# A change to a kernel

A Trainium2 kernel in raw Bass. Each change is traced through the code before it is run; then its result is given, and at the end why.

## The inputs

The reference program's inputs, by name, type and shape:

~~~text
x: float32 [32, 64, 256]
ctx_2048: float32 [32, 64, 256]
mask_BxS2_bf1: bool [32, 64]
L0_xattn_ln1_w: float32 [256]
L0_xattn_ln1_b: float32 [256]
L0_xattn_q_w: float32 [256, 256]
L0_xattn_q_b: float32 [256]
L0_xattn_k_w: float32 [256, 256]
L0_xattn_k_b: float32 [256]
L0_xattn_v_w: float32 [256, 256]
L0_xattn_v_b: float32 [256]
L0_xattn_cproj_w: float32 [256, 256]
L0_xattn_cproj_b: float32 [256]
L0_xattn_ln2_w: float32 [256]
L0_xattn_ln2_b: float32 [256]
L0_xattn_fc_w: float32 [256, 1024]
L0_xattn_fc_b: float32 [1024]
L0_xattn_proj_w: float32 [1024, 256]
L0_xattn_proj_b: float32 [256]
~~~

## The kernel

This version passes the check below. Parts that the changes do not touch are left out, as marked.

~~~python
from contextlib import ExitStack
import numpy as np
import concourse.bass as bass
from concourse import mybir
F32 = mybir.dt.float32
F32R = mybir.dt.float32r
BF16 = mybir.dt.bfloat16
U8 = mybir.dt.uint8
ALU = mybir.AluOpType
ACT = mybir.ActivationFunctionType
AX = mybir.AxisListType
P = 128
B, S, D, H = 32, 64, 256, 16
HD = D // H
INNER = 4 * D
N = B * S
KC = D // P
MB = INNER // P
GT = 256
TT = GT // P
G = N // GT
BG = GT // S
HP = H // 2
EPS = 1e-5
SCALE = 1.0 / float(np.sqrt(np.float32(HD)))
MASKED = -(2.0 ** 100)
PARTS = 3
Q_SLOTS = (0, 0, 0, 1, 1, 2)
K_SLOTS = (0, 1, 2, 0, 1, 0)
MASK_ROW = HD * len(Q_SLOTS)
LOADS_Q = len(Q_SLOTS)
LOADS_K = len(K_SLOTS) + 1
FC_CHUNKS = MB // 2
LOOPED = False
PAIR_OF_ONES = float(np.array([0x3F803F80], np.uint32).view(np.float32)[0])
COLS = {"ln1_w": 0, "ln1_b": 2, "q_b": 4, "k_b": 6, "v_b": 8, "ln2_w": 10, "ln2_b": 12, "fc_b": 14}
N_COLS = 14 + MB
def head_pos(h):
    return (h % 8) * 2 + h // 8
class Group:
    def __init__(self, j, c):
        self.j, self.c = j, c
        self.slot = c % 2
    def count(self, per_group, k=0):
        const = per_group * self.c + k
        if isinstance(self.j, int):
            return 2 * per_group * self.j + const
        return self.j * (2 * per_group) + const
    def loads(self, per_load, before=0):
        const = per_load * (self.c // 2 + 1 - before)
        if isinstance(self.j, int):
            return per_load * self.j + const
        return self.j * per_load + const
    def start(self):
        return self.count(GT)
def wait(eng, sem, value):
    if isinstance(value, int) and value <= 0:
        return
    eng.wait_ge(sem, value)
def build(nc, x, ctx_t, mask, cols, cproj_b, proj_b, q_w, k_w, v_w, cproj_w, fc_w, proj_w, out):
# ... lines 61 to 64 left out
    with ExitStack() as stack:
        def sb(name, shape, dt=F32):
            return stack.enter_context(nc.sbuf_tensor(name, shape, dt))
        def psum(name, shape, dt=F32):
            return stack.enter_context(nc.psum_tensor(name, shape, dt))
        def sem(name):
            return stack.enter_context(nc.semaphore(name))
        names = ("q", "k", "v", "c")
        w_raw = {n: sb(f"w_raw_{n}", [P, KC, D]) for n in names}
        w_hi = {n: sb(f"w_hi_{n}", [P, KC, D], F32R) for n in names}
        w_lo = {n: sb(f"w_lo_{n}", [P, KC, D], F32R) for n in names}
        fc_raw = sb("fc_raw", [P, KC, INNER])
        fc_hi = sb("fc_hi", [P, KC, INNER], F32R)
        fc_lo = sb("fc_lo", [P, KC, INNER], F32R)
        proj_raw = sb("proj_raw", [P, MB, D])
        proj_hi = sb("proj_hi", [P, MB, D], F32R)
        proj_lo = sb("proj_lo", [P, MB, D], F32R)
        col = sb("col", [P, N_COLS])
# ... lines 83 to 110 left out
        q_stack = [sb(f"q_stack{s}", [P, H, GT], BF16) for s in range(2)]
        k_stack = [sb(f"k_stack{s}", [P, H, GT], BF16) for s in range(2)]
        v_bd = [sb(f"v_bd{s}", [P, BG, HP, 2, HD]) for s in range(2)]
# ... lines 114 to 140 left out
        bank5 = psum("bank5", [P, 2, 256])
        bank6 = psum("bank6", [P, 2, 256])
        bank7 = psum("bank7", [P, 2, KC, P])
        n_t_ps = bank4[0:PARTS * H, 0, 0:P]
        fc_bank = [bank4, bank5, bank4, bank5]
        w_loaded = {n: sem(f"w_loaded_{n}") for n in ("q", "k", "v", "c", "fc", "proj")}
# ... lines 147 to 159 left out
        stacks_set = [sem(f"stacks_set{s}") for s in range(2)]
        v_zeroed = sem("v_zeroed")
        mask_ready = sem("mask_ready")
        vb_repeated = sem("vb_repeated")
        w_high = sem("w_high")
        w_split = sem("w_split")
        bias_summed = sem("bias_summed")
        bias_ready = sem("bias_ready")
# ... lines 168 to 182 left out
        q_second = sem("q_second")
# ... lines 184 to 202 left out
        var1_made = sem("var1_made")
        z_made = sem("z_made")
        k_left = sem("k_left")
        q_left = sem("q_left")
# ... lines 207 to 216 left out
        rs1_made = sem("rs1_made")
# ... lines 218 to 221 left out
        q_third = sem("q_third")
        o_split = sem("o_split")
        block = stack.enter_context(nc.Block())
        def set_stack(eng, s, stacks, word):
            eng.memset(stacks[s][MASK_ROW:P, :, :].rearrange("p h t -> p (h t)").bitcast(F32), word) \
               .then_inc(stacks_set[s], 1)
        def first_full(c):
            return c.c == 0 and isinstance(c.j, int)
        def mlp_out(t, last):
            return bank7[:, 0, :, :].rearrange("p k t -> p (k t)") if t and last else bank6[:, t, :]
        def run_steps(eng, first_step, step, first=3, last=G - 2):
            first_step(Group(0, 0))
            step(Group(0, 1), Group(0, 0), None)
            for i in range(1, first):
                step(Group(0, i + 1), Group(0, i), Group(0, i - 1))
            if LOOPED:
                with eng.Fori(0, (last - first + 1) // 2) as j:
                    for c in range(2):
                        step(Group(j, c + first + 1), Group(j, c + first), Group(j, c + first - 1))
            else:
                for i in range(first, last + 1):
                    step(Group(0, i + 1), Group(0, i), Group(0, i - 1))
            for i in range(last + 1, G + 1):
                step(Group(0, i + 1) if i + 1 < G else None, Group(0, i) if i < G else None, Group(0, i - 1))
        @block.sync
        def _(sp):
            def stack_up(g, name, slots, stacks, stacked, made):
                for k in range(PARTS):
                    sp.wait_ge(made[k], g.count(1, 1))
                    for n in range(len(slots)):
                        if slots[n] == k:
                            sp.dma_start(stacks[g.slot][HD * n:HD * (n + 1), :, :]
                                         .rearrange("r (h m) t -> r h (m t)", m=KC),
                                         part[name, k][:].rearrange("p m t -> p (m t)")) \
                              .then_inc(stacked[g.slot], 16)
            def stack_mask(g):
                sp.dma_start(k_stack[g.slot][MASK_ROW:MASK_ROW + 1, :, :],
                             mask_row[0:1, bass.ds(g.start(), GT)].unsqueeze(1).broadcast_to([1, H, GT])) \
                  .then_inc(k_stacked[g.slot], 16)
            def stack_k(g):
                stack_up(g, "k", K_SLOTS, k_stack, k_stacked, (k_lead, k_second, k_third))
            def stack_q(g):
                stack_up(g, "q", Q_SLOTS, q_stack, q_stacked, (q_lead, q_second, q_third))
            def first_step(a):
                stack_k(a)
                sp.wait_ge(stacks_set[0], 1)
                sp.wait_ge(mask_ready, 1)
                stack_mask(a)
                stack_q(a)
            def step(a, b, c, ahead=True):
                if a is not None:
                    if c is None:
                        sp.wait_ge(stacks_set[1], 2)
                    wait(sp, shifted, a.count(4, -4))
                    stack_mask(a)
                    stack_k(a)
                    stack_q(a)
                    if ahead:
                        load_x(Group(a.j, a.c + 1))
                        load_ctx(Group(a.j, a.c + 1))
                if c is not None and b is not None:
                    sp.wait_ge(y_made, c.count(1, 1))
                    sp.dma_start(out_rows[:, bass.ds(c.count(TT), TT), :], y[c.slot][:]).then_inc(stored[c.slot], 16)
                if b is None:
                    for t in range(TT):
                        sp.wait_ge(y_made, c.count(1, 1 + t))
                        sp.dma_start(out_rows[:, c.count(TT, t), :], y[c.slot][:, t, :]).then_inc(stored[c.slot], 16)
            def load_x(g):
                wait(sp, z_made, g.count(1, -1))
                wait(sp, xb_made, g.count(1, -1))
                sp.dma_start(x_in[g.slot][:], x_rows[:, bass.ds(g.count(TT), TT), :]).then_inc(x_loaded[g.slot], 16)
            def load_ctx(g):
                wait(sp, ctx_split, g.count(1, -1))
                sp.dma_start(ctx_in[g.slot][:],
                             ctx_v[:, :, bass.ds(g.start(), GT)]).then_inc(ctx_loaded[g.slot], 16)
            def load_w(name, dst, w):
                sp.dma_start(dst[:], w.rearrange("(k p) n -> p k n", p=P)).then_inc(w_loaded[name], 16)
# ... lines 299 to 327 left out
        def _(pool):
            gp = nc.gpsimd
            gp.memset(ident[:], 0.0).then_inc(idents_zeroed, 1)
            gp.memset(ident_b[:], 0.0).then_inc(idents_zeroed, 1)
            gp.memset(power[:], -0.5)
            pool.wait_ge(idents_zeroed, 2)
            for t in (ident, ident_b):
                gp.affine_select(out=t[:], in_=t[:], compare_op=ALU.not_equal, fill=1.0, base=0,
                                 pattern=[[-1, P]], channel_multiplier=1).then_inc(idents_ready, 1)
            def set_select():
                gp.memset(select[:], 0.0).then_inc(select_set, 1)
                for k in range(PARTS):
                    pool.wait_ge(select_set, 1 + k)
                    gp.affine_select(out=select[:], in_=select[:], compare_op=ALU.not_equal, fill=1.0, base=-H * k,
                                     pattern=[[-2, HP], [-1, 2], [0, S]], channel_multiplier=1) \
                      .then_inc(select_set, 1)
            def rest_of_ctx(a):
                pool.wait_ge(ctx_loaded[a.slot], a.loads(16))
                wait(pool, v_made, a.count(1))
                pool.wait_ge(ctx_high, a.count(1, 1))
                gp.tensor_tensor(ctx_lo[:], ctx_in[a.slot][:], ctx_hi[:].bitcast(F32),
                                 ALU.subtract).then_inc(ctx_split, 1)
            def scale_1(a):
                pool.wait_ge(var1_made, a.count(1, 1))
                wait(pool, z_made, a.count(1))
                gp.tensor_tensor(rs1[:], ve1[:], power[:], ALU.pow).then_inc(rs1_made, 1)
            def x_and_bias(a):
                pool.wait_ge(x_loaded[a.slot], a.loads(16))
                wait(pool, hid_made, a.count(2, -2))
                gp.tensor_tensor(xb[a.slot][:], x_in[a.slot][:],
                                 c_bias[:].unsqueeze(1).broadcast_to([P, TT, D]), ALU.add).then_inc(xb_made, 1)
            def first_step(a):
                pool.wait_ge(idents_ready, 2)
                scale_1(a)
                for s in range(2):
                    gp.memset(v_bd[s][:], 0.0).then_inc(v_zeroed, 1)
                third(a, "k", k_second, k_stacked, 16 * LOADS_K, k_third)
                pool.wait_ge(bias_ready, 2)
                x_and_bias(a)
                third(a, "q", q_second, q_stacked, 16 * LOADS_Q, q_third)
                set_select()
            def step(a, b, c):
                if a is not None:
                    rest_of_ctx(a)
                    scale_1(a)
                if c is not None and b is not None:
                    row_scale(c, 1)
                    keep_hidden(c, 1)
                if a is not None:
                    third(a, "k", k_second, k_stacked, 16 * LOADS_K, k_third)
                    x_and_bias(a)
                if b is not None:
                    rest_of_o(b, 0)
                if a is not None:
                    third(a, "q", q_second, q_stacked, 16 * LOADS_Q, q_third)
                if b is not None:
                    rest_of_o(b, 1)
                    row_scale(b, 0)
                    keep_hidden(b, 0)
                if b is not None and a is None:
                    row_scale(b, 1)
                    keep_hidden(b, 1)
            def third(g, n, second, stacked, per_load, made):
                pool.wait_ge(second, g.count(1, 1))
                before = Group(g.j, g.c - 1)
                if not (isinstance(g.j, int) and g.c == 0):
                    wait(pool, stacked[before.slot], before.loads(per_load))
                gp.tensor_tensor(part[n, 2][:], rest[n][:], part[n, 1][:], ALU.subtract).then_inc(made, 1)
            def row_scale(g, p):
                pool.wait_ge(var2_made, g.count(2, p + 1))
                gp.tensor_tensor(rs2[:, p:p + 1], ve2[:, p:p + 1], power[:, 0:1], ALU.pow).then_inc(rs2_made, 1)
            def keep_hidden(g, p):
                pool.wait_ge(hid_made, g.count(2, p + 1))
                if p == 0:
                    wait(pool, y_made, g.count(1, -1))
                gp.tensor_tensor(hb[g.slot][:, p, :], hid[:, p, :], pb_rows[:], ALU.add).then_inc(hb_made, 1)
            def rest_of_o(g, p):
                pool.wait_ge(o_high, g.count(2, p + 1))
                wait(pool, projected, g.count(2, p))
                gp.tensor_tensor(o_lo[:], o[:], o_hi[:].bitcast(F32), ALU.subtract).then_inc(o_split, 1)
            run_steps(pool, first_step, step)
        @block.scalar
        def _(act):
            sc = nc.scalar
            def fetch_table(func):
                sc.activation(table_scratch[:], power[0:1, 0:1], func)
            def lead(g, n, made, bank, bias, stacked, per_load, first):
                act.wait_ge(made, g.count(1, 1))
                before = Group(g.j, g.c - 1)
                if not (isinstance(g.j, int) and g.c == 0):
                    wait(act, stacked[before.slot], before.loads(per_load))
                for m in range(KC):
                    last = sc.activation(part[n, 0][:, m, :], bank[:, m, :], ACT.Identity, bias=bias[:, m:m + 1])
                last.then_inc(first, 1)
            def second(g, n, left, made):
                act.wait_ge(left, g.count(1, 1))
                sc.copy(part[n, 1][:], rest[n][:]).then_inc(made, 1)
            def keep_maxima(g, p):
                act.wait_ge(n_turned, g.count(2, p + 1))
                wait(act, shifted, g.count(4, 2 * p))
                sc.copy(n_t[:], n_t_ps).then_inc(n_kept, 1)
            def exp(g, p):
                wait(act, weighed, g.count(2, p - 1))
                for s in range(2):
                    act.wait_ge(shifted, g.count(4, 2 * p + s + 1))
                    sc.activation(probs[p][:, 4 * s:4 * s + 4, :, :],
                                  scores[:, s, :].rearrange("p (h b q) -> p h b q", h=4, b=2),
                                  ACT.Exp, scale=SCALE).then_inc(exped, 1)
            def o_lead(g, p):
                act.wait_ge(o_made, g.count(2, p + 1))
                wait(act, projected, g.count(2, p))
                sc.copy(o_hi[:], o[:]).then_inc(o_high, 1)
            def chunk(g, m):
                act.wait_ge(fc_made, g.count(4, m + 1))
                for h in range(2):
                    last = sc.activation(gelu[:, 2 * m + h, :], fc_bank[m][:, h, :], ACT.Gelu_apprx_tanh,
                                         bias=fc_bias[:, 2 * m + h:2 * m + h + 1])
                last.then_inc(gelued, 1)
            def high(dst, src, count):
                sc.copy(dst[:], src[:]).then_inc(count, 1)
            def high_of_ctx(a):
                act.wait_ge(ctx_loaded[a.slot], a.loads(16))
                wait(act, v_made, a.count(1))
                high(ctx_hi, ctx_in[a.slot], ctx_high)
            def keep_even_v(a, zeroed=False):
                act.wait_ge(v_made, a.count(1, 1))
                if zeroed:
                    act.wait_ge(v_zeroed, 2)
                wait(act, weighed, a.count(2, -2))
                for par in range(2):
                    last = sc.copy(
                        v_bd[a.slot][S * par:S * par + S, :, :, par, :]
                        .rearrange("p (t b) h d -> p t b h d", b=2)[:, :, 0, :, :],
                        bank6[0:S, :, :].rearrange("p t (h w d) -> p t h w d", w=2, d=HD)[:, :, :, par, :])
                last.then_inc(v_even_kept, 1)
            def high_of_z(a):
                act.wait_ge(z_turned, a.count(1, 1))
                wait(act, q_made, a.count(1))
                high(z_hi, bank1, z_high)
            def lead_k(a):
                lead(a, "k", k_made, bank0, col[:, COLS["k_b"]:COLS["k_b"] + KC], k_stacked, 16 * LOADS_K, k_lead)
            def lead_q(a):
                lead(a, "q", q_made, bank1, q_bias, q_stacked, 16 * LOADS_Q, q_lead)
            def first_step(a):
                act.wait_ge(w_loaded["k"], 16)
                high(w_hi["k"], w_raw["k"], w_high)
                high_of_ctx(a)
                act.wait_ge(w_loaded["q"], 16)
                act.wait_ge(col_loaded, 16)
                for k in range(KC):
                    w1 = col[:, COLS["ln1_w"] + k:COLS["ln1_w"] + k + 1]
                    last = sc.activation(w_hi["q"][:, k, :], w_raw["q"][:, k, :], ACT.Copy, scale=w1)
                last.then_inc(w_high, 1)
                act.wait_ge(w_loaded["v"], 16)
                high(w_hi["v"], w_raw["v"], w_high)
                lead_k(a)
                high_of_z(a)
                second(a, "k", k_left, k_second)
                act.wait_ge(bias_ready, 1)
                lead_q(a)
                second(a, "q", q_left, q_second)
                keep_even_v(a, zeroed=True)
                act.wait_ge(w_loaded["c"], 16)
                high(w_hi["c"], w_raw["c"], w_high)
                act.wait_ge(w_loaded["fc"], 16)
                for k in range(KC):
                    w2 = col[:, COLS["ln2_w"] + k:COLS["ln2_w"] + k + 1]
                    sc.activation(fc_hi[:, k, :], fc_raw[:, k, :], ACT.Copy, scale=w2).then_inc(w_high, 1)
                act.wait_ge(idents_ready, 2)
            def step(a, b, c):
                if a is not None:
                    high_of_ctx(a)
                if b is not None:
                    fetch_table(ACT.Exp)
                if a is not None:
                    lead_k(a)
                if b is not None:
                    keep_maxima(b, 0)
                if b is not None:
                    exp(b, 0)
                if a is not None:
                    high_of_z(a)
                    second(a, "k", k_left, k_second)
                if b is not None:
                    keep_maxima(b, 1)
                if c is not None:
                    act.wait_ge(z2_turned, c.count(1, 1))
                    wait(act, fc_made, c.count(4))
                    high(z2_hi, bank0, z2_high)
                if b is not None:
                    exp(b, 1)
                if c is not None:
                    fetch_table(ACT.Gelu_apprx_tanh)
                if a is not None:
                    keep_even_v(a, zeroed=c is None)
                    lead_q(a)
                    second(a, "q", q_left, q_second)
                if b is not None:
                    o_lead(b, 0)
                if c is not None:
                    if c.c == 0 and isinstance(c.j, int):
                        act.wait_ge(bias_ready, 3)
                    chunk(c, 0)
                    chunk(c, 1)
                    chunk(c, 2)
                if b is not None:
                    o_lead(b, 1)
                if c is not None:
                    chunk(c, 3)
                if b is not None and c is None:
                    act.wait_ge(w_loaded["proj"], 16)
                    high(proj_hi, proj_raw, w_high)
            run_steps(act, first_step, step)
        @block.vector
        def _(dve):
            ve = nc.vector
            def rest_of_w(name, count):
                dve.wait_ge(w_high, count)
                ve.tensor_tensor(w_lo[name][:], w_raw[name][:], w_hi[name][:].bitcast(F32),
                                 ALU.subtract).then_inc(w_split, 1)
            def carry_wait():
                ve.memset(wait_carrier[:], 0.0)
            def maxima(g, p):
                dve.wait_ge(scored, g.count(2, p + 1))
                ve.reduce_max(mx[:], scores[:, :, :].rearrange("p s (h k) -> p (s h) k", k=S),
                              AX.X).then_inc(maxed, 1)
                dve.wait_ge(maxed, g.count(2, p + 1))
                wait(dve, n_turned, g.count(2, p))
                ve.tensor_scalar(n_parts[:, 0, :], mx[:], -1.0, None, ALU.mult).then_inc(n_lead, 1)
                dve.wait_ge(n_lead, g.count(2, p + 1))
                ve.scalar_tensor_tensor(n_rest[:], mx[:], -1.0, n_parts[:, 0, :],
                                        ALU.mult, ALU.subtract).then_inc(n_left, 1)
                dve.wait_ge(n_left, g.count(2, p + 1))
                ve.tensor_copy(n_parts[:, 1, :], n_rest[:]).then_inc(n_second, 1)
                dve.wait_ge(n_second, g.count(2, p + 1))
                ve.tensor_tensor(n_parts[:, 2, :], n_rest[:], n_parts[:, 1, :], ALU.subtract).then_inc(n_split, 1)
            def hidden(g, p):
                bank = (bank1, bank5)[p]
# ... lines 566 to 576 left out
            def normal2(g, p):
                dve.wait_ge(rs2_made, g.count(2, p + 1))
                wait(dve, z2_turned, g.count(1))
                ve.tensor_scalar(z2[:, p, :], hid[:, p, :], mv2[:, p, 0:1], rs2[:, p:p + 1],
                                 ALU.subtract, ALU.mult).then_inc(z2_made, 1)
            def left(g, n, lead, bank, bias, second, rest_made):
                dve.wait_ge(lead, g.count(1, 1))
                wait(dve, second, g.count(1))
                for m in range(KC):
                    last = ve.scalar_tensor_tensor(rest[n][:, m, :], bank[:, m, :], bias[:, m:m + 1],
                                                   part[n, 0][:, m, :], ALU.add, ALU.subtract)
                last.then_inc(rest_made, 1)
            def outputs(g, p):
                dve.wait_ge(weighed, g.count(2, p + 1))
                ve.reciprocal(recip[:], bank7[:, 1, :, :]).then_inc(recip_made, 1)
                dve.wait_ge(recip_made, g.count(2, p + 1))
                wait(dve, o_split, g.count(2, p))
                ve.tensor_tensor(o[:], bank7[:, 0, :, :], recip[:], ALU.mult).then_inc(o_made, 1)
            def parts_of(g, m):
                dve.wait_ge(gelued, g.count(4, m + 1))
                wait(dve, mlp_made, g.count(1))
                ve.tensor_copy(g_hi[:, 2 * m:2 * m + 2, :], gelu[:, 2 * m:2 * m + 2, :]).then_inc(g_high, 1)
                dve.wait_ge(g_high, g.count(4, m + 1))
                ve.tensor_tensor(g_lo[:, 2 * m:2 * m + 2, :], gelu[:, 2 * m:2 * m + 2, :],
                                 g_hi[:, 2 * m:2 * m + 2, :].bitcast(F32), ALU.subtract).then_inc(g_split, 1)
            def stats1(a):
                dve.wait_ge(x_loaded[a.slot], a.loads(16))
                for t in range(TT):
                    last = ve.bn_stats(st1[:, t, :], x_in[a.slot][:, t, :])
                last.then_inc(st1_made, 1)
            def variance1(a):
                dve.wait_ge(st1_made, a.count(1, 1))
                carry_wait()
                for t in range(TT):
                    last = ve.bn_aggr(mv1[:, t, :], st1[:, t, :])
                last.then_inc(mv1_made, 1)
                dve.wait_ge(mv1_made, a.count(1, 1))
                ve.tensor_scalar(ve1[:], mv1[:, :, 1], EPS, None, ALU.add).then_inc(var1_made, 1)
            def normal1(a):
                dve.wait_ge(rs1_made, a.count(1, 1))
                wait(dve, z_turned, a.count(1))
                for t in range(TT):
                    last = ve.tensor_scalar(z[:, t, :], x_in[a.slot][:, t, :], mv1[:, t, 0:1], rs1[:, t:t + 1],
                                            ALU.subtract, ALU.mult)
                last.then_inc(z_made, 1)
            def left_k(a):
                left(a, "k", k_lead, bank0, col[:, COLS["k_b"]:COLS["k_b"] + KC], k_third, k_left)
            def left_q(a):
                left(a, "q", q_lead, bank1, q_bias, q_third, q_left)
            def keep_odd_v(a):
                dve.wait_ge(v_made, a.count(1, 1))
                wait(dve, weighed, a.count(2, -2))
                for par in range(2):
                    last = ve.tensor_copy(
                        v_bd[a.slot][S * par:S * par + S, :, :, par, :]
                        .rearrange("p (t b) h d -> p t b h d", b=2)[:, :, 1, :, :],
                        bank6[S:P, :, :].rearrange("p t (h w d) -> p t h w d", w=2, d=HD)[:, :, :, par, :])
                last.then_inc(v_odd_kept, 1)
            def rest_of_z(a):
                dve.wait_ge(z_high, a.count(1, 1))
                wait(dve, q_made, a.count(1))
                ve.tensor_tensor(z_lo[:], bank1[:], z_hi[:].bitcast(F32), ALU.subtract).then_inc(z_split, 1)
            def first_step(a):
                rest_of_w("k", 1)
                dve.wait_ge(ctx_high, 1)
                ve.tensor_tensor(ctx_lo[:], ctx_in[0][:], ctx_hi[:].bitcast(F32), ALU.subtract).then_inc(ctx_split, 1)
                stats1(a)
                variance1(a)
                dve.wait_ge(col_loaded, 16)
                ve.tensor_copy(vb_rep[:], col[:, COLS["v_b"]:COLS["v_b"] + KC].unsqueeze(2)
                               .broadcast_to([P, KC, P])).then_inc(vb_repeated, 1)
                ve.memset(ones_bd[:], 0.0).then_inc(ones_zeroed, 1)
                dve.wait_ge(ones_zeroed, 1)
                for w in range(2):
                    ve.memset(ones_bd[S * w:S * w + S, w, :], 1.0).then_inc(ones_ready, 1)
                normal1(a)
                dve.wait_ge(w_high, 2)
                for k in range(KC):
                    w1 = col[:, COLS["ln1_w"] + k:COLS["ln1_w"] + k + 1]
                    last = ve.scalar_tensor_tensor(w_lo["q"][:, k, :], w_raw["q"][:, k, :], w1,
                                                   w_hi["q"][:, k, :].bitcast(F32), ALU.mult, ALU.subtract)
                last.then_inc(w_split, 1)
                rest_of_w("v", 3)
                dve.wait_ge(mask_loaded, 16)
                ve.tensor_scalar(mask_row[:], mask_u8[:], 1.0, -MASKED, ALU.subtract,
                                 ALU.mult).then_inc(mask_ready, 1)
                left_k(a)
                rest_of_z(a)
                set_stack(ve, 0, k_stack, 0.0)
                dve.wait_ge(bias_summed, 1)
                ve.tensor_tensor(q_bias[:], bank7[:, 0, 0, 0:KC], col[:, COLS["q_b"]:COLS["q_b"] + KC],
                                 ALU.add).then_inc(bias_ready, 1)
                left_q(a)
                set_stack(ve, 0, q_stack, PAIR_OF_ONES)
                dve.wait_ge(bias_summed, 2)
                dve.wait_ge(rows_loaded, 32)
                ve.tensor_tensor(c_bias[:], bank5[:, 0, :], cb_rows[:], ALU.add).then_inc(bias_ready, 1)
                dve.wait_ge(v_zeroed, 2)
                keep_odd_v(a)
                set_stack(ve, 1, k_stack, 0.0)
                set_stack(ve, 1, q_stack, PAIR_OF_ONES)
                rest_of_w("c", 4)
            def step(a, b, c):
                if a is not None:
                    stats1(a)
                if c is None or first_full(c):
                    maxima(b, 0)
                if a is not None:
                    variance1(a)
# ... lines 686 to 690 left out
                    normal2(c, 1)
                if a is not None:
                    left_k(a)
                    rest_of_z(a)
                if b is not None:
                    maxima(b, 1)
                    outputs(b, 0)
                if c is not None:
                    dve.wait_ge(z2_high, c.count(1, 1))
                    wait(dve, fc_made, c.count(4))
                    ve.tensor_tensor(z2_lo[:], bank0[:], z2_hi[:].bitcast(F32), ALU.subtract).then_inc(z2_split, 1)
                if a is not None:
                    keep_odd_v(a)
                    left_q(a)
                if c is not None:
                    parts_of(c, 0)
                    parts_of(c, 1)
                if b is not None:
                    outputs(b, 1)
                if c is not None:
# ... lines 711 to 720 left out
                if c is not None and b is not None:
                    dve.wait_ge(mlp_made, c.count(1, 1))
                    dve.wait_ge(hb_made, c.count(2, 2))
                    wait(dve, stored[c.slot], c.loads(16, before=1))
                    ve.tensor_tensor(y[c.slot][:], bank6[:], hb[c.slot][:], ALU.add).then_inc(y_made, 1)
                if b is None:
                    dve.wait_ge(stored[c.slot], c.loads(16, before=1))
                    for t in range(TT):
                        dve.wait_ge(mlp_made, c.count(1, 1 + t))
                        dve.wait_ge(hb_made, c.count(2, 1 + t))
                        ve.tensor_tensor(y[c.slot][:, t, :], mlp_out(t, last=True), hb[c.slot][:, t, :],
                                         ALU.add).then_inc(y_made, 1)
                if c is None:
                    for k in range(KC):
                        w2 = col[:, COLS["ln2_w"] + k:COLS["ln2_w"] + k + 1]
                        dve.wait_ge(w_high, 5 + k)
                        ve.scalar_tensor_tensor(fc_lo[:, k, :], fc_raw[:, k, :], w2, fc_hi[:, k, :].bitcast(F32),
                                                ALU.mult, ALU.subtract).then_inc(w_split, 1)
                    dve.wait_ge(w_high, 7)
                    ve.tensor_tensor(proj_lo[:], proj_raw[:], proj_hi[:].bitcast(F32),
                                     ALU.subtract).then_inc(w_split, 1)
                    dve.wait_ge(bias_summed, 3)
                    ve.tensor_tensor(fc_bias[:], bank5[:, 1, 0:MB], col[:, COLS["fc_b"]:COLS["fc_b"] + MB],
                                     ALU.add).then_inc(bias_ready, 1)
            run_steps(dve, first_step, step)
        @block.tensor
        def _(pe):
            mm = nc.tensor.matmul
            def three_pass(out_ap, a_hi, a_lo, b_hi, b_lo, first, last):
                mm(out_ap, a_hi, b_hi, start=first, stop=False, skip_group_check=True)
                mm(out_ap, a_lo, b_hi, start=False, stop=False, skip_group_check=True)
                return mm(out_ap, a_hi, b_lo, start=False, stop=last, skip_group_check=True)
            def by_feature(bank, name, r_hi, r_lo):
                for m in range(KC):
                    cols_m = slice(P * m, P * m + P)
                    for k in range(KC):
                        last = three_pass(bank[:, m, :], w_hi[name][:, k, cols_m], w_lo[name][:, k, cols_m],
                                          r_hi[:, k, :], r_lo[:, k, :], m == 0 and k == 0, k == KC - 1)
                return last
            def turn(bank, src):
                for t in range(TT):
                    for k in range(KC):
                        last = nc.tensor.transpose(bank[:, k, P * t:P * t + P], src[:, t, P * k:P * k + P], ident[:])
                return last
# ... lines 765 to 774 left out
            def turn_maxima(g, p):
                pe.wait_ge(n_split, g.count(2, p + 1))
                mm(n_t_ps, n_parts[:].rearrange("p k h -> p (k h)"), ident_b[:], start=True, stop=True,
                   skip_group_check=True).then_inc(n_turned, 1)
            def shift(g, p):
                q, k = q_stack[g.slot], k_stack[g.slot]
                pe.wait_ge(n_kept, g.count(2, p + 1))
                for s in range(2):
                    for i in range(4):
                        mm(scores[:, s, P * i:P * i + P], select[:, 4 * s + i, :, :].rearrange("r w k -> r (w k)"),
                           n_t[:], start=(i == 0), stop=False, skip_group_check=True)
                    for i in range(4):
                        for b in range(2):
                            rows = slice(S * (2 * p + b), S * (2 * p + b) + S)
                            for par in range(2):
                                pos = head_pos(2 * (4 * s + i) + par)
                                last = mm(scores[S * par:S * par + S, s, P * i + S * b:P * i + S * b + S],
                                          k[:, pos, rows], q[:, pos, rows], start=False, stop=True,
                                          skip_group_check=True)
                    last.then_inc(shifted, 1)
            def weigh(g, p):
                pe.wait_ge(exped, g.count(4, 2 * p + 2))
                wait(pe, o_made, g.count(2, p))
                for half in range(KC):
                    for b in range(2):
                        cols_b = slice(S * b, S * b + S)
                        for kind in range(2):
                            for i in range(4):
                                hp = 4 * half + i
                                w = ones_bd[:] if kind else v_bd[g.slot][:, 2 * p + b, hp, :, :]
                                last = mm(bank7[32 * i:32 * i + 32, kind, half, cols_b],
                                          w.rearrange("p w d -> p (w d)"), probs[p][:, hp, b, :],
                                          start=True, stop=True, skip_group_check=True)
                last.then_inc(weighed, 1)
            def project(g, p, g_next):
                pe.wait_ge(o_split, g.count(2, p + 1))
                if p == 0:
                    if g_next is not None:
                        pe.wait_ge(q_left, g_next.count(1, 1))
                    bank = bank1
                else:
                    bank = bank5
                for k in range(KC):
                    last = three_pass(bank[:, 0, :], o_hi[:, k, :], o_lo[:, k, :], w_hi["c"][:, k, :],
                                      w_lo["c"][:, k, :], k == 0, k == KC - 1)
                last.then_inc(projected, 1)
            def fc_chunk(g, m):
                bank = fc_bank[m]
                for h in range(2):
                    cols_m = slice(P * (2 * m + h), P * (2 * m + h) + P)
                    for k in range(KC):
                        last = three_pass(bank[:, h, :], fc_hi[:, k, cols_m], fc_lo[:, k, cols_m],
                                          z2_hi[:, k, :], z2_lo[:, k, :], h == 0 and k == 0, k == KC - 1)
                last.then_inc(fc_made, 1)
            def make_k(a):
                pe.wait_ge(ctx_split, a.count(1, 1))
                wait(pe, z2_split, a.count(1, -2))
                by_feature(bank0, "k", ctx_hi, ctx_lo).then_inc(k_made, 1)
            def make_v(a, t):
                if t == 0:
                    wait(pe, y_made, a.count(1, -2))
                rows = slice(P * t, P * t + P)
                for k in range(KC):
                    last = three_pass(bank6[:, t, :], ctx_hi[:, k, rows], ctx_lo[:, k, rows],
                                      w_hi["v"][:, k, :], w_lo["v"][:, k, :], t == 0 and k == 0, k == KC - 1)
                if t == TT - 1:
                    last.then_inc(v_made, 1)
            def turn_z(a):
                pe.wait_ge(z_made, a.count(1, 1))
                wait(pe, hid_made, a.count(2, -3))
                turn(bank1, z).then_inc(z_turned, 1)
            def make_q(a):
                pe.wait_ge(z_split, a.count(1, 1))
                by_feature(bank1, "q", z_hi, z_lo).then_inc(q_made, 1)
            def column_sums(out_cols, w_name_raw, vec, blocks):
                for m in range(blocks):
                    for k in range(KC):
                        last = mm(out_cols[:, m:m + 1], w_name_raw[:, k, P * m:P * m + P],
                                  col[:, COLS[vec] + k:COLS[vec] + k + 1],
                                  start=(m == 0 and k == 0), stop=(k == KC - 1), skip_group_check=True)
                last.then_inc(bias_summed, 1)
            def first_step(a):
                pe.wait_ge(w_split, 1)
                make_k(a)
                pe.wait_ge(idents_ready, 2)
                turn_z(a)
                pe.wait_ge(col_loaded, 16)
                pe.wait_ge(w_loaded["q"], 16)
                column_sums(bank7[:, 0, 0, 0:KC], w_raw["q"], "ln1_b", KC)
                pe.wait_ge(w_split, 2)
                make_q(a)
                pe.wait_ge(w_split, 3)
                make_v(a, 0)
                make_v(a, 1)
                pe.wait_ge(w_loaded["c"], 16)
                pe.wait_ge(vb_repeated, 1)
                for k in range(KC):
                    last = mm(bank5[:, 0, :], vb_rep[:, k, :], w_raw["c"][:, k, :], start=(k == 0),
                              stop=(k == KC - 1), skip_group_check=True)
                last.then_inc(bias_summed, 1)
            def first_score(g):
                pe.wait_ge(k_stacked[g.slot], g.loads(16 * LOADS_K))
                pe.wait_ge(q_stacked[g.slot], g.loads(16 * LOADS_Q))
                score(g, 0)
            def mlp(g, m, t, last_group=False):
                rows = slice(P * t, P * t + P)
                for k in (2 * m, 2 * m + 1):
                    last = three_pass(mlp_out(t, last_group), g_hi[:, k, rows], g_lo[:, k, rows],
                                      proj_hi[:, k, :], proj_lo[:, k, :],
                                      k == 0 and (t == 0 or last_group), k == MB - 1)
                return last
            def step(a, b, c):
# ... lines 887 to 890 left out
                if c is not None and b is not None:
                    if first_full(c):
                        pe.wait_ge(bias_ready, 3)
                    project(c, 1, a)
                if a is not None:
                    make_k(a)
                if early:
                    if c is None:
                        pe.wait_ge(stacks_set[0], 2)
                    first_score(b)
                if a is not None:
# ... lines 902 to 914 left out
                    score(b, 1)
                    if c is None:
                        pe.wait_ge(v_even_kept, 1)
                        pe.wait_ge(v_odd_kept, 1)
                        pe.wait_ge(ones_ready, 2)
                    weigh(b, 0)
                if a is not None and not early:
                    make_v(a, 1)
                if b is not None:
                    turn_maxima(b, 1)
                if c is not None:
                    pe.wait_ge(z2_made, c.count(2, 2))
                    if a is not None:
                        pe.wait_ge(k_left, a.count(1, 1))
                    turn(bank0, z2).then_inc(z2_turned, 1)
                if b is not None:
                    shift(b, 1)
                if a is not None:
                    make_q(a)
                if c is not None:
                    pe.wait_ge(z2_split, c.count(1, 1))
                    if first_full(c):
                        pe.wait_ge(w_split, 7)
                    fc_chunk(c, 0)
                    pe.wait_ge(hid_made, c.count(2, 2))
# ... lines 940 to 945 left out
                        fc_chunk(c, m)
                if b is not None:
                    if c is None:
                        pe.wait_ge(w_split, 4)
                    project(b, 0, a)
                if c is None:
                    pe.wait_ge(w_loaded["fc"], 16)
                    pe.wait_ge(bias_ready, 2)
                    column_sums(bank5[:, 1, 0:MB], fc_raw, "ln2_b", MB)
                elif b is not None:
                    if a is not None:
                        pe.wait_ge(v_even_kept, a.count(1, 1))
                        pe.wait_ge(v_odd_kept, a.count(1, 1))
                    else:
                        pe.wait_ge(y_made, c.count(1))
# ... lines 961 to 979 left out
_INS = ("x", "ctx_t", "mask", "cols", "cproj_b", "proj_b", "q_w", "k_w", "v_w", "cproj_w", "fc_w", "proj_w")
def kernel(**inputs):
    import concourse.bacc as bacc
    from concourse.bass_utils import run_bass_kernel_spmd
    def by_partition(name):
        return np.asarray(inputs["L0_xattn_" + name]).reshape(-1, P).T
    def head_minor(w):
        halves = w.reshape(*w.shape[:-1], KC, P // HD, HD)
        return np.swapaxes(halves, -1, -2).reshape(w.shape)
# ... lines 989 to 1001 left out
    args = [nc.dram_tensor(f"in_{n}", a.shape, mybir.dt.from_np(a.dtype), kind="ExternalInput").ap()
            for n, a in arrays.items()]
    out = nc.dram_tensor("out", (N, D), F32, kind="ExternalOutput").ap()
# ... lines 1005 to 1008 left out
~~~

## The check

Each version is built for the chip and then run in the instruction-level simulator with its race detector on. The run must end, and the outputs must be finite and agree with the reference within bounds. A version can fail by a data race, a semaphore race, a deadlock, NaN or inf, wrong values, a read of memory that it has not written, or a refusal by the build. The simulator fills memory that was never written with NaN and refuses most reads of bytes that still belong to an earlier tile.

## Change 1, to the kernel above

~~~diff
--- before.py
+++ after.py
@@ -356,37 +356,46 @@
                 wait(pool, hid_made, a.count(2, -2))
                 gp.tensor_tensor(xb[a.slot][:], x_in[a.slot][:],
                                  c_bias[:].unsqueeze(1).broadcast_to([P, TT, D]), ALU.add).then_inc(xb_made, 1)
+            def set_stacks(s):
+                set_stack(gp, s, k_stack, 0.0)
+                set_stack(gp, s, q_stack, PAIR_OF_ONES)
+                pool.wait_ge(stacks_set[s], 2)
             def first_step(a):
+                set_select()
                 pool.wait_ge(idents_ready, 2)
                 scale_1(a)
-                for s in range(2):
-                    gp.memset(v_bd[s][:], 0.0).then_inc(v_zeroed, 1)
+                set_stacks(0)
+                gp.memset(v_bd[0][:], 0.0).then_inc(v_zeroed, 1)
                 third(a, "k", k_second, k_stacked, 16 * LOADS_K, k_third)
-                pool.wait_ge(bias_ready, 2)
-                x_and_bias(a)
+                gp.memset(v_bd[1][:], 0.0).then_inc(v_zeroed, 1)
                 third(a, "q", q_second, q_stacked, 16 * LOADS_Q, q_third)
-                set_select()
+                set_stacks(1)
             def step(a, b, c):
                 if a is not None:
                     rest_of_ctx(a)
                     scale_1(a)
-                if c is not None and b is not None:
-                    row_scale(c, 1)
+                if c is None:
+                    pool.wait_ge(bias_ready, 2)
+                    x_and_bias(b)
+                if c is not None:
+                    if b is not None:
+                        row_scale(c, 1)
+                    keep_hidden(c, 0)
                     keep_hidden(c, 1)
                 if a is not None:
                     third(a, "k", k_second, k_stacked, 16 * LOADS_K, k_third)
                     x_and_bias(a)
-                if b is not None:
+                if b is not None and c is not None:
                     rest_of_o(b, 0)
                 if a is not None:
                     third(a, "q", q_second, q_stacked, 16 * LOADS_Q, q_third)
                 if b is not None:
+                    if c is None:
+                        rest_of_o(b, 0)
                     rest_of_o(b, 1)
                     row_scale(b, 0)
-                    keep_hidden(b, 0)
                 if b is not None and a is None:
                     row_scale(b, 1)
-                    keep_hidden(b, 1)
             def third(g, n, second, stacked, per_load, made):
                 pool.wait_ge(second, g.count(1, 1))
                 before = Group(g.j, g.c - 1)
@@ -480,8 +489,8 @@
                 last.then_inc(w_high, 1)
                 act.wait_ge(w_loaded["v"], 16)
                 high(w_hi["v"], w_raw["v"], w_high)
+                high_of_z(a)
                 lead_k(a)
-                high_of_z(a)
                 second(a, "k", k_left, k_second)
                 act.wait_ge(bias_ready, 1)
                 lead_q(a)
@@ -499,17 +508,25 @@
                     high_of_ctx(a)
                 if b is not None:
                     fetch_table(ACT.Exp)
-                if a is not None:
+                if c is None:
+                    act.wait_ge(w_loaded["proj"], 16)
+                    high(proj_hi, proj_raw, w_high)
                     lead_k(a)
                 if b is not None:
                     keep_maxima(b, 0)
+                if a is not None and c is not None:
+                    lead_k(a)
                 if b is not None:
                     exp(b, 0)
                 if a is not None:
                     high_of_z(a)
                     second(a, "k", k_left, k_second)
+                if c is None:
+                    lead_q(a)
                 if b is not None:
                     keep_maxima(b, 1)
+                if c is None:
+                    second(a, "q", q_left, q_second)
                 if c is not None:
                     act.wait_ge(z2_turned, c.count(1, 1))
                     wait(act, fc_made, c.count(4))
@@ -520,23 +537,23 @@
                     fetch_table(ACT.Gelu_apprx_tanh)
                 if a is not None:
                     keep_even_v(a, zeroed=c is None)
+                if a is not None and c is not None:
                     lead_q(a)
-                    second(a, "q", q_left, q_second)
-                if b is not None:
-                    o_lead(b, 0)
-                if c is not None:
-                    if c.c == 0 and isinstance(c.j, int):
+                if c is not None:
+                    if first_full(c):
                         act.wait_ge(bias_ready, 3)
                     chunk(c, 0)
+                if a is not None and c is not None:
+                    second(a, "q", q_left, q_second)
+                if b is not None:
+                    o_lead(b, 0)
+                if c is not None:
                     chunk(c, 1)
                     chunk(c, 2)
                 if b is not None:
                     o_lead(b, 1)
                 if c is not None:
                     chunk(c, 3)
-                if b is not None and c is None:
-                    act.wait_ge(w_loaded["proj"], 16)
-                    high(proj_hi, proj_raw, w_high)
             run_steps(act, first_step, step)
         @block.vector
         def _(dve):
@@ -656,26 +673,27 @@
                     last = ve.scalar_tensor_tensor(w_lo["q"][:, k, :], w_raw["q"][:, k, :], w1,
                                                    w_hi["q"][:, k, :].bitcast(F32), ALU.mult, ALU.subtract)
                 last.then_inc(w_split, 1)
-                rest_of_w("v", 3)
                 dve.wait_ge(mask_loaded, 16)
                 ve.tensor_scalar(mask_row[:], mask_u8[:], 1.0, -MASKED, ALU.subtract,
                                  ALU.mult).then_inc(mask_ready, 1)
+                rest_of_z(a)
                 left_k(a)
-                rest_of_z(a)
-                set_stack(ve, 0, k_stack, 0.0)
+                rest_of_w("v", 3)
                 dve.wait_ge(bias_summed, 1)
                 ve.tensor_tensor(q_bias[:], bank7[:, 0, 0, 0:KC], col[:, COLS["q_b"]:COLS["q_b"] + KC],
                                  ALU.add).then_inc(bias_ready, 1)
                 left_q(a)
-                set_stack(ve, 0, q_stack, PAIR_OF_ONES)
+                dve.wait_ge(v_zeroed, 2)
+                keep_odd_v(a)
                 dve.wait_ge(bias_summed, 2)
                 dve.wait_ge(rows_loaded, 32)
                 ve.tensor_tensor(c_bias[:], bank5[:, 0, :], cb_rows[:], ALU.add).then_inc(bias_ready, 1)
-                dve.wait_ge(v_zeroed, 2)
-                keep_odd_v(a)
-                set_stack(ve, 1, k_stack, 0.0)
-                set_stack(ve, 1, q_stack, PAIR_OF_ONES)
                 rest_of_w("c", 4)
+                for k in range(KC):
+                    w2 = col[:, COLS["ln2_w"] + k:COLS["ln2_w"] + k + 1]
+                    dve.wait_ge(w_high, 5 + k)
+                    ve.scalar_tensor_tensor(fc_lo[:, k, :], fc_raw[:, k, :], w2, fc_hi[:, k, :].bitcast(F32),
+                                            ALU.mult, ALU.subtract).then_inc(w_split, 1)
             def step(a, b, c):
                 if a is not None:
                     stats1(a)
@@ -694,6 +712,9 @@
                     rest_of_z(a)
                 if b is not None:
                     maxima(b, 1)
+                if c is None:
+                    left_q(a)
+                if b is not None:
                     outputs(b, 0)
                 if c is not None:
                     dve.wait_ge(z2_high, c.count(1, 1))
@@ -701,6 +722,11 @@
                     ve.tensor_tensor(z2_lo[:], bank0[:], z2_hi[:].bitcast(F32), ALU.subtract).then_inc(z2_split, 1)
                 if a is not None:
                     keep_odd_v(a)
+                if c is None:
+                    dve.wait_ge(w_high, 7)
+                    ve.tensor_tensor(proj_lo[:], proj_raw[:], proj_hi[:].bitcast(F32),
+                                     ALU.subtract).then_inc(w_split, 1)
+                elif a is not None:
                     left_q(a)
                 if c is not None:
                     parts_of(c, 0)
@@ -731,14 +757,6 @@
                         ve.tensor_tensor(y[c.slot][:, t, :], mlp_out(t, last=True), hb[c.slot][:, t, :],
                                          ALU.add).then_inc(y_made, 1)
                 if c is None:
-                    for k in range(KC):
-                        w2 = col[:, COLS["ln2_w"] + k:COLS["ln2_w"] + k + 1]
-                        dve.wait_ge(w_high, 5 + k)
-                        ve.scalar_tensor_tensor(fc_lo[:, k, :], fc_raw[:, k, :], w2, fc_hi[:, k, :].bitcast(F32),
-                                                ALU.mult, ALU.subtract).then_inc(w_split, 1)
-                    dve.wait_ge(w_high, 7)
-                    ve.tensor_tensor(proj_lo[:], proj_raw[:], proj_hi[:].bitcast(F32),
-                                     ALU.subtract).then_inc(w_split, 1)
                     dve.wait_ge(bias_summed, 3)
                     ve.tensor_tensor(fc_bias[:], bank5[:, 1, 0:MB], col[:, COLS["fc_b"]:COLS["fc_b"] + MB],
                                      ALU.add).then_inc(bias_ready, 1)
@@ -847,12 +865,12 @@
                 pe.wait_ge(z_split, a.count(1, 1))
                 by_feature(bank1, "q", z_hi, z_lo).then_inc(q_made, 1)
             def column_sums(out_cols, w_name_raw, vec, blocks):
-                for m in range(blocks):
+                for m in blocks:
                     for k in range(KC):
                         last = mm(out_cols[:, m:m + 1], w_name_raw[:, k, P * m:P * m + P],
                                   col[:, COLS[vec] + k:COLS[vec] + k + 1],
                                   start=(m == 0 and k == 0), stop=(k == KC - 1), skip_group_check=True)
-                last.then_inc(bias_summed, 1)
+                return last
             def first_step(a):
                 pe.wait_ge(w_split, 1)
                 make_k(a)
@@ -860,7 +878,7 @@
                 turn_z(a)
                 pe.wait_ge(col_loaded, 16)
                 pe.wait_ge(w_loaded["q"], 16)
-                column_sums(bank7[:, 0, 0, 0:KC], w_raw["q"], "ln1_b", KC)
+                column_sums(bank7[:, 0, 0, 0:KC], w_raw["q"], "ln1_b", range(KC)).then_inc(bias_summed, 1)
                 pe.wait_ge(w_split, 2)
                 make_q(a)
                 pe.wait_ge(w_split, 3)
@@ -872,6 +890,9 @@
                     last = mm(bank5[:, 0, :], vb_rep[:, k, :], w_raw["c"][:, k, :], start=(k == 0),
                               stop=(k == KC - 1), skip_group_check=True)
                 last.then_inc(bias_summed, 1)
+                pe.wait_ge(w_loaded["fc"], 16)
+                pe.wait_ge(bias_ready, 2)
+                column_sums(bank5[:, 1, 0:MB], fc_raw, "ln2_b", range(MB // 2))
             def first_score(g):
                 pe.wait_ge(k_stacked[g.slot], g.loads(16 * LOADS_K))
                 pe.wait_ge(q_stacked[g.slot], g.loads(16 * LOADS_Q))
@@ -918,6 +939,8 @@
                         pe.wait_ge(v_odd_kept, 1)
                         pe.wait_ge(ones_ready, 2)
                     weigh(b, 0)
+                if c is None:
+                    make_q(a)
                 if a is not None and not early:
                     make_v(a, 1)
                 if b is not None:
@@ -929,7 +952,7 @@
                     turn(bank0, z2).then_inc(z2_turned, 1)
                 if b is not None:
                     shift(b, 1)
-                if a is not None:
+                if a is not None and c is not None:
                     make_q(a)
                 if c is not None:
                     pe.wait_ge(z2_split, c.count(1, 1))
@@ -949,9 +972,7 @@
                         pe.wait_ge(w_split, 4)
                     project(b, 0, a)
                 if c is None:
-                    pe.wait_ge(w_loaded["fc"], 16)
-                    pe.wait_ge(bias_ready, 2)
-                    column_sums(bank5[:, 1, 0:MB], fc_raw, "ln2_b", MB)
+                    column_sums(bank5[:, 1, 0:MB], fc_raw, "ln2_b", range(MB // 2, MB)).then_inc(bias_summed, 1)
                 elif b is not None:
                     if a is not None:
                         pe.wait_ge(v_even_kept, a.count(1, 1))
~~~

### Trace

1. The hunks in order.
- Pool: `set_stacks(s)` moves here from DVE (`k_stack`, `q_stack` rows 96..127, `stacks_set`), `set_select()` goes first, `x_and_bias` of group 0 moves to the first `step`, both `keep_hidden` calls move to the `c` phase (`hid`, `hb`, `hb_made`), and the first `rest_of_o(b, 0)` follows `third(a, "q")`.
- ACT `first_step`: `high_of_z` before `lead_k`.
- ACT `step`: `proj_hi` copy early (`w_high` 7). With `c is None`, `lead_q` and `second(q)` come earlier. Otherwise `lead_k` follows `keep_maxima(b, 0)` and `chunk(c, 0)` precedes `second(q)` and `o_lead(b, 0)`.
- DVE `first_step`: reordered, stack memsets gone, `fc_lo` added (`w_split` 5, 6).
- DVE `step`: `left_q(a)` early and `proj_lo` early (`w_split` 7) for `c is None`.
- PE: `column_sums` takes a range; the fc sums in `bank5[:, 1, 0:MB]` are split into columns 0..3 (`first_step`) and 4..7 (first `step`); `make_q(a)` is early for `c is None`.

2. Stack memsets against the mask DMA. `MASK_ROW` = 96. `set_stack` writes rows 96..127, and `stack_mask` writes row 96 of `k_stack`. SP waits `sp.wait_ge(stacks_set[0], 1)`. Pool issues the `k_stack` memset first and the `q_stack` memset second, both adding 1. Could the second one meet the wait? The Trainium skill, GPSIMD Engine Reference, says an instruction completes when all eight cores are done, and that each core starts the next instruction after finishing its share of the present one. The second memset therefore cannot be complete while the first is not, so value 1 means `k_stack` is set. Slot 1 uses `stacks_set[1], 2`. The stacking DMAs write rows 0..95 only. A memset into SBUF from partition 96 viewed as F32 is a legal Pool operation.

3. Semaphore totals. `w_high`: k 1, q 2, v 3, c 4, fc 5 and 6, proj 7, the same numbering as before. `w_split`: k 1, q 2, v 3, c 4, fc 5 and 6, proj 7; PE waits 3 before `make_v`, 4 before `project`, 7 before `fc_chunk`, and each still names the right write. `bias_ready`: `q_bias` 1, `c_bias` 2, `fc_bias` 3. `bias_summed` reaches 3 at the second half of the fc sums. The counts agree.

4. Cycles in `first_step`. DVE now runs `rest_of_z` before `left_k`; ACT gives `z_high` first, after `w_high` 3, needing only `z_turned`. DVE `left_k` needs `k_lead`, next on ACT. `rest_of_w("v", 3)` follows, then PE `make_v`. `keep_odd_v` needs `v_zeroed` 2, which Pool gives after `third(a, "k")`, needing `k_second`, which follows `k_left`. The `fc_lo` waits on `w_high` 5 and 6 depend on ACT `keep_even_v`, which needs `v_made` and `v_zeroed`, both free of later DVE work. PE waits `bias_ready` 2, given by DVE after `bias_summed` 2, issued just before on PE. No cycle forms.

5. Cycles in the first `step` (a=1, b=0). PE: `weigh(b, 0)`, `make_q(1)`, `turn_maxima(b, 1)`. `make_q(1)` needs `z_split` 2, from DVE `rest_of_z`, which precedes `maxima(b, 1)`. ACT `lead_q(1)` waits `q_made` 2 and `q_stacked[0]` 96, then `keep_maxima(0, 1)` waits `n_turned` 2; PE issues them in that order. DVE `left_q(1)` follows `maxima(0, 1)`, so `n_split` 2 is out before DVE blocks on `q_lead` 2. ACT `second(q)` then has `q_left` 2. `project(0, 0, a)` needs `o_split` 1; Pool reaches it after `third(1, "q")`, which needs `q_second` 2, given earlier on ACT than `o_lead(0, 0)`. The chain ends cleanly.

6. The split accumulation in bank5. The first half has `start=True` at m=0, k=0. The Trainium skill, PSUM — Partial Sum Buffer, states that such a matmul clears the written-bits of the whole bank on its quadrants, and that a later matmul without the flag overwrites where the bit is clear and adds where it is set. Columns 4..7 of `bank5[:, 1, :]` stay clear, so for m=4, k=0 overwrites and k=1 adds. Does another matmul touch bank5 between the halves? In the printed first step `project(b, 0, a)` uses bank1, and `project(c, 1, a)` and `fc_chunk` need `c`. The DVE read of `bank5[:, 0, :]` for `c_bias` is finished at `bias_ready` 2, before the first half. The only later reader waits `bias_summed` 3. The `score` body is left out. The printed lines leave the sums right.

7. Moved `keep_hidden(c, 0)`, a read of `hid[:, 0, :]`. With c=0 it waits `hid_made` 1, and `keep_hidden(0, 1)` waits 2. Who next writes `hid[:, 0, :]`? DVE `hidden(b=1, 0)`, whose body and call sites are left out. On the printed chain: Pool issues both `keep_hidden(c)` before `rest_of_o(b, 0)`; `project(1, 0)` waits `o_split` 3, from that later Pool instruction; `hidden` is tied to bank1 or bank5, which `project` fills. By the core order of step 2, `o_split` 3 implies the earlier reads are done. For `hb[slot]`, c=2 waits `y_made` 1, the read of `hb[0]` by group 0. `hb_made` runs 2c+1, 2c+2, and DVE waits `c.count(2, 2)`: 2 for c=0, 8 for c=3. At the last trip (b None, c=7) Pool waits `hid_made` 15 and 16 and `y_made` 6; DVE waits `hb_made` 15 and 16. `row_scale` keeps its counts: (6,1) is 14, (7,0) 15, (7,1) 16.

8. Moved `x_and_bias(0)`. It reads `x_in[0]`; `load_x(2)` waits `xb_made` 1 before overwriting it. It comes before `x_and_bias(1)`, so the counts keep their order. `rest_of_ctx(1)` and `scale_1(1)` stand in front of it and need nothing that depends on `xb_made`. `c_bias` is covered by `pool.wait_ge(bias_ready, 2)`.

9. Steady ACT order (a=4, b=3, c=2). `lead_k(4)` after `keep_maxima(3, 0)` needs `n_turned` 7; DVE `maxima(3, 0)` is not behind `left_k(4)` in the printed order, though lines 686 to 690 and parts of the PE `step` are left out. `chunk(2, 0)` waits `fc_made` 9; PE `fc_chunk(c, 0)` follows `make_q(4)` and precedes `project(3, 0)`, and waits `z2_split` 3 and `hid_made` 6, neither behind `second(q)` or `o_lead(3, 0)`. Bank4 holds both `n_t_ps` and chunk 0: `shift(b, 1)` waits `n_kept` before `fc_chunk(c, 0)` is issued. Bank0 is still released through `pe.wait_ge(k_left, ...)`.

10. `select` is now written earlier; its reader `shift(0, 0)` lies behind `q_stacked[0]`, which follows `q_third` 1, a later Pool instruction. `part["q", 0]` is guarded by the `stacked` wait in `lead`, and `rest["q"]` by `q_third` 1 in `left`.

11. No fault was found on the printed lines. The riskiest new access is the second half of the fc sums, accumulating in bank5 without a start flag; it is closed by `start=(m == 0 and k == 0)` of the first half behind `pe.wait_ge(bias_ready, 2)`. Next comes the later read of `hid[:, 0, :]`, closed by `pe.wait_ge(o_split, ...)` in `project`. The forecast is a pass.

Verdict before the run: it passes the check (chance of passing: 77 in 100).

### Result

The version failed with a data race.

~~~text
RaceCondition: Serialization hazard (Pool instruction with Q7 core 6 writing SBUF partitions 96-111 then Pool instruction with Q7 core 0 writing SBUF partitions 96-111): the earlier instruction is Pool instruction #15 and engine Pool is only synchronized with Pool instructions through #13 when the current instruction issues; two Q7 cores both reading, or both writing, the same 16 SBUF partitions at the same time can corrupt data and hang the Pool engine (seen on trn2 hardware). Make the Pool engine wait for the earlier instruction's completion before it issues the current one.
Earlier instruction:
I-304 :  PL TensorTensor wait:S[var1_made]>=1 out=[dt.float32@rs1_set:[[2, 128], [1, 2]]] in=[dt.float32@ve1_set:[[2, 128], [1, 2]], dt.float32@power_set:[[2, 128], [1, 2]]] op=AluOpType.pow  update:S[rs1_made]++1
Current instruction:
I-305 :  PL Memset out=[dt.float32@k_stack0_set+196608:[[2048, 32], [1, 2048]]] mode=Const constant=0  update:S[stacks_set0]++1
~~~

## Trying a fix

The earlier instruction is the `pow` of `scale_1(a)`: it writes `rs1` over 128 partitions, so Q7 core 6 serves 96-111. The current one is the `k_stack[0]` memset of `set_stacks(0)`: it starts at `MASK_ROW` = 96, and cores count from the operand's start, so core 0 serves 96-111. The pow is Pool instruction #15, while Pool has waited only through #13. Moving `set_stack` to Pool, at `set_stacks(0)` directly after `scale_1(a)`, set this off. `set_stacks(1)` repeats the slip behind `third(a, "q")`, a 128-partition subtract. Each call needs Pool to wait for the preceding instruction's completion: `rs1_made` 1 and `q_third` 1. The closing `stacks_set[s]` wait already covers the way back to partition 0, and the paired memsets share their start. Waiting at both calls keeps the move.

~~~diff
--- before.py
+++ after.py
@@ -365,4 +365,5 @@
                 pool.wait_ge(idents_ready, 2)
                 scale_1(a)
+                pool.wait_ge(rs1_made, 1)
                 set_stacks(0)
                 gp.memset(v_bd[0][:], 0.0).then_inc(v_zeroed, 1)
@@ -370,4 +371,5 @@
                 gp.memset(v_bd[1][:], 0.0).then_inc(v_zeroed, 1)
                 third(a, "q", q_second, q_stacked, 16 * LOADS_Q, q_third)
+                pool.wait_ge(q_third, 1)
                 set_stacks(1)
             def step(a, b, c):
~~~

Both waits name the increment of the Pool instruction directly in front, so no instruction with another core mapping is in flight when a memset at partition 96 issues. Neither wait depends on later work, so no cycle arises, and no count changes: the next `rs1_made` and `q_third` increments follow the waits on Pool. The remaining risk is a fault hidden behind this early stop, in the reordered ACT and PE steps or on left-out lines. A pass is more likely than not. Chance of passing: 80 in 100.

The patched version passed the check.

The run confirms that the patch closes the reported pair, and the check finds no other fault in the patched version; the patched version was not run on a chip. The patch cures the fault and keeps the stack memsets on Pool. It gives up the overlap between those memsets and the instruction before each pair. No run tested the `q_third` wait alone, so its need rests on the rule.

## Why change 1 failed

The deciding rule comes from the message: two Q7 cores must not both read, or both write, the same 16 partitions at once, whichever tensors they touch. The Trainium skill, GPSIMD Engine Reference, agrees that consecutive Pool instructions are no barrier between cores. On trn2 such a meeting has been seen to corrupt data and hang the engine, as the message says; whether the cores meet depends on timing, and this version was not run on a chip. Before the change these memsets ran on DVE, so no Q7 core issued them.

The trace in hindsight. Step 2 went wrong. It closed with "A memset into SBUF from partition 96 viewed as F32 is a legal Pool operation." It tested the two memsets against each other and against the DMAs, but not against the Pool instruction in front of them, `scale_1(a)` for slot 0 and `third(a, "q", ...)` for slot 1.

The printed code gave a sign: `set_stacks` ends with `pool.wait_ge(stacks_set[s], 2)`, a wait by Pool on its own memsets, and it has no matching wait at its start. Step 11 then ranked the bank5 sums as the riskiest access and left the engine move out.

The semaphore totals of step 3 hold on a recount, and the patched version bears out the forecasts of steps 4 and 5 that no cycle forms. Step 9 misplaces one wait: it says that `fc_chunk(c, 0)` waits `hid_made` 6, but `pe.wait_ge(hid_made, c.count(2, 2))` stands after `fc_chunk(c, 0)` in the printed code. The slip has no part in this failure.

To carry over. When an instruction is moved onto Pool, compare it with the Pool instructions before and after it that may be in flight together with it. Where different start partitions let two different cores both read, or both write, the same 16 partitions, Pool needs a completion wait or an explicit drain between the two instructions, even where they touch different tensors. A self-wait on one side only calls for a look at the other side.
